# A change to a kernel

A Trainium2 kernel in raw Bass. Each change is traced through the code before it is run; then its result is given, and at the end why.

## The inputs

The reference program's inputs, by name, type and shape:

~~~text
L0_attn_x: float32 [2, 2048, 256]
L0_attn_norm_w: float32 [256]
L0_attn_in_proj_w: float32 [1024, 256]
L0_attn_conv_w: float32 [512, 4]
L0_attn_conv_b: float32 [512]
L0_attn_x_proj_w: float32 [48, 512]
L0_attn_dt_proj_w: float32 [512, 16]
L0_attn_dt_proj_b: float32 [512]
L0_attn_A_log: float32 [512, 16]
L0_attn_D: float32 [512]
L0_attn_out_proj_w: float32 [256, 512]
L0_ffn_w1_w: float32 [1024, 256]
L0_ffn_w1_s: float32 [1024]
L0_ffn_w2_w: float32 [1024, 256]
L0_ffn_w2_s: float32 [1024]
L0_ffn_h1_w: float32 [1024, 1024]
L0_ffn_h1_s: float32 [1024]
L0_ffn_h2_w: float32 [1024, 1024]
L0_ffn_h2_s: float32 [1024]
L0_ffn_w3_w: float32 [256, 1024]
L0_ffn_w3_s: float32 [256]
~~~

## The kernel

This version passes the check below. Parts that the changes do not touch are left out, as marked.

~~~python
from contextlib import ExitStack
import concourse.bass as bass
from concourse import mybir
ALU = mybir.AluOpType
ACT = mybir.ActivationFunctionType
AX = mybir.AxisListType
F32 = mybir.dt.float32
F32R = mybir.dt.float32r
I32 = mybir.dt.int32
P = 128
T = 256
TT = T // P
# ... lines 13 to 15 left out
class Steps:
    def __init__(self, sem, names):
        self.sem, self.names = sem, list(names)
        self.per_chunk = len(self.names)
    def at(self, chunk, name):
        return chunk * self.per_chunk + (2 * self.per_chunk + self.names.index(name) + 1)
    def piece(self, chunk, index):
        return chunk * (16 * self.per_chunk) + index * 16 + (2 * self.per_chunk + 1) * 16
def build(nc, x, in_proj, x_proj, dt_proj, out_proj, w1, w2, h1, h2, w3, cols, w3_s, out):
    B, L, DM = x.shape
    R, DI = dt_proj.shape
    N = (x_proj.shape[1] - R) // 2
# ... lines 28 to 30 left out
    CHUNKS = B * L // T
    PER_SEQ = L // T
    assert B == 2 and PER_SEQ % 2 == 0 and N % 2 == 0 and (DT, KM, HM, TT) == (4, 2, 8, 2) and DM == T
    at, col_at = 0, {}
# ... lines 35 to 39 left out
    x_in = x.rearrange("b (c t p) d -> (b c) p t d", t=TT, p=P)
    x_out = out.rearrange("b (c t p) d -> (b c) p t d", t=TT, p=P)
    ctx = ExitStack()
    with ctx:
# ... lines 44 to 47 left out
        def sem(name):
            return ctx.enter_context(nc.semaphore(name))
# ... lines 50 to 66 left out
        xh = sb("xh", [P, TT, DM])
# ... lines 68 to 77 left out
        hn = e_sp[:, 0:2, :]
        hT = e_sp[:, 2:4, :]
        dtx = xdbl[AT_DT:AT_DT + R, :]
        all_stats = sb("stats", [P, 3, TT, 6])
        hstat, tstat, fstat = (all_stats[:, i, :, :] for i in range(3))
        moments = sb("moments", [P, 3, TT, 2])
        hmv, tmv, fmv = (moments[:, i, :, :] for i in range(3))
# ... lines 85 to 119 left out
        END_PIECES = LAYER_PIECES + TT * HM
        dA = [pb(f"dA{i}", [P, 2, T]) for i in range(2)]
        sT = [pb(f"sT{i}", [P, DI]) for i in range(TT)]
        hP = [pb(f"hP{i}", [P, 2, T]) for i in range(2)]
        fP = [pb(f"fP{i}", [P, 2, T]) for i in range(2)]
# ... lines 125 to 132 stand in the diff
        acc_vec = Steps(sem("acc_vec"), [f"y{t}_{n}" for n in range(N) for t in range(TT)])
        tail_vec = Steps(sem("tail_vec"),
                         ["y_d0", "y_d1", "yz0", "yz1", "o_add", "o_stats", "o_aggr", "x_stats", "x_aggr", "xf_lo"] + [f"b{m}" for i in B_ORDER for m in (2 * i, 2 * i + 1)])
        end_vec = Steps(sem("end_vec"),
                        ["stats", "aggr"])
        head_act = Steps(sem("head_act"),
                         ["hn", "hT", "halo", "u0", "u1", "cbase", "silu0", "silu1",
                          "zs", "dtx", "ct", "v0", "v1", "e", "l", "first_decay"])
        decay_act = Steps(sem("decay_act"), [f"{k}{n}" for n in range(N) for k in ("e01_", "e23_")])
        carry_act = Steps(sem("carry_act"), [f"h{n}" for n in range(N)])
        tail_act = Steps(sem("tail_act"),
# ... lines 144 to 146 left out
        end_act = Steps(sem("end_act"), [f"h2_{m}" for m in range(HM - 1)]
                        + ["gelu2_0", f"h2_{HM - 1}", "gelu2_1", "hi2_0", "hi2_1", "w3", "norm"])
        head_pe = Steps(sem("head_pe"), ["hT", "z0", "z1", "u0", "u1", "xp", "cT", "d0", "d1"])
        turn_pe = Steps(sem("turn_pe"), [f"t{t}_{n}" for n in range(N) for t in range(TT)])
        tail_pe = Steps(sem("tail_pe"),
                        ["yT0", "yT1", "out", "xfT"] + [f"a{i}" for i in range(HM // 2)] + [f"b{i}" for i in B_ORDER]
                        + [f"h1_{m}" for m in range(HM)])
        end_pe = Steps(sem("end_pe"), [f"h2_{m}" for m in range(HM)] + ["w3"])
        head_pool = Steps(sem("head_pool"), ["first_rate", "X"])
        ROOT = ["minus", "w", "h", "g", "s", "sw", "n", "r", "nmr"]
        head_ln = Steps(sem("head_ln"), ["minus", "w1", "v", "w", "h", "g", "s", "sw", "n", "r", "nmr", "mr"])
        tail_ln = Steps(sem("tail_ln"), [f"{s}_{k}" for s in "ox" for k in ROOT])
        end_ln = Steps(sem("end_ln"), ROOT)
        carry_pool = Steps(sem("carry_pool"), ["low", "high"])
        scan_pool = Steps(sem("scan_pool"), [f"{k}{n}" for n in range(N) for k in ("product", "dBu")])
        tail_pool = Steps(sem("tail_pool"), ["x1", "lo0_1", "lo0_0"])
        end_pool = Steps(sem("end_pool"), ["lo1_0", "lo1_1", "lo2_0", "lo2_1", "out", "sum"])
        xh_in = Steps(sem("xh_in"), ["dma"] * 15 + ["landed"])
        xt_in = Steps(sem("xt_in"), ["dma"] * 15 + ["landed"])
        b_stored = Steps(sem("b_stored"), ["dma"] * 15 + ["landed"])
        b_in = [Steps(sem(f"b_in{i}"), range(LOADS // 2)) for i in range(2)]
        out_stored = Steps(sem("out_stored"), ["dma"] * 15 + ["landed"])
        tail_piece_in = Steps(sem("tail_piece_in"), range(TAIL_PIECES))
        tail_piece_used = Steps(sem("tail_piece_used"), range(TAIL_PIECES))
        end_piece_in = Steps(sem("end_piece_in"), range(END_PIECES))
        end_piece_used = Steps(sem("end_piece_used"), range(END_PIECES))
        M = range(HM)
        last_pe = Steps(sem("last_pe"),
# ... lines 175 to 177 left out
        last_act = Steps(sem("last_act"),
# ... lines 179 to 184 left out
        last_vec = Steps(sem("last_vec"),
                         ["y_d0", "y_d1", "yz0", "yz1", "e1_lo6", "e1_lo7", "o_add", "o_stats", "o_aggr", "e2_lo0",
                          "x1", "x_stats", "x_aggr"] + [f"e2_lo{m}" for m in range(1, 7)] + ["xf_lo", "e2_lo7", "ab_p0"]
# ... lines 188 to 191 left out
        last_pool = Steps(sem("last_pool"), ["e1_lo_low", "e1_lo_mid"])
        last_ln = Steps(sem("last_ln"), [f"{s}_{k}" for s in "oxef" for k in ROOT])
        last_stored = sem("last_stored")
        first_vec = Steps(sem("first_vec"),
                          ["x_stats", "x_aggr"] + [f"tap{q}_{k}" for q in range(2) for k in range(CONV - 1)]
                          + ["sum0", "res0", "sum1", "res1", "delta0", "X0", "delta1", "X1"])
        first_act = Steps(sem("first_act"),
                          ["hn", "halo", "hT", "u0", "base0", "u1", "base1", "silu0", "zs0", "silu1", "zs1",
                           "dtx", "v0", "e0", "v1", "e1", "ct", "l0", "l1"])
        first_pe = Steps(sem("first_pe"), ["hT", "u0", "u1", "z0", "z1", "xp", "d0", "d1", "cT"])
# ... lines 202 to 231 left out
        def start(eng, *steps):
            for s in steps:
                eng.sem_inc(s.sem, 2 * s.per_chunk)
        def iterate(engine, body):
            body(0, 0, 0, scan=True, head=True)
            body(1, 1, 1, scan=True, head=True, tail=True)
            for c in range(2, CHUNKS - 1):
                body(c, c % 2, c % 3, scan=True, head=True, tail=True, end=True,
# ... lines 240 to 245 stand in the diff
            return (n + third) % 3
        def slot_before(c, n):
            return (c, n - 3) if n >= 3 else (c - 1, n - 3 + N)
        USES = (["yT0", "yT1", "out"] + [f"h2_{m}" for m in range(HM)] + ["xfT", "w3"] + [f"a{i}" for i in range(HM // 2)]
                + [f"b{i}" for i in B_ORDER] + [f"h1_{m}" for m in range(HM)])
        def ring(par, use):
            return fP[(par + USES.index(use)) % 2]
        def last_reader(c, use, tail=True, end=True):
            def reader(c, name):
                if name[:2] == "yT":
                    return tail_vec, c - 1, f"yz{name[2]}"
                if name == "out":
                    return tail_vec, c - 1, "o_add"
                if name == "xfT":
                    return tail_vec, c - 1, "xf_lo"
# ... lines 261 to 266 left out
                return (tail_act if name[0] == "a" else tail_vec), c - 1, f"{name[0]}{2 * int(name[1:]) + 1}"
            assert len(USES) % 2 == 1
            at = USES.index(use) - 2
            while at >= 0:
                of_end = USES[at] == "w3" or USES[at].startswith("h2")
                if end if of_end else tail:
# ... lines 273 to 275 left out
        LAST = CHUNKS - 1
        def is_last(f):
            return isinstance(f, int) and f == LAST - 1
# ... lines 279 to 303 left out
        def _(sp):
            start(sp, xh_in, xt_in, out_stored, tail_piece_in, end_piece_in)
            sp.sem_inc(tail_piece_in.sem, 30 * TAIL_PIECES)
            sp.sem_inc(end_piece_in.sem, 30 * END_PIECES)
            sp.dma_start(xh[:, :, :], x_in[0]).then_inc(xh_in.sem, 16)
# ... lines 309 to 329 left out
            sp.wait_ge(first_act.sem, first_act.at(0, "hn"))
            sp.dma_start(xh[:, :, :], x_in[1]).then_inc(xh_in.sem, 16)
# ... lines 332 to 341 left out
            def body(c, par, third, scan=False, head=False, tail=False, end=False, prepare=False,
                     seq_start=None, head_seq_start=None):
                if isinstance(c, int) and c == 1:
                    sp.wait_ge(flag_set, 2)
                    some_lo[0] = sp.value_load(some_inexact[0:1, 0:1], min_val=0, max_val=1)
                if end:
                    with sp.If(some_lo[0] != 0):
# ... lines 349 to 352 left out
                                sp.dma_start(piece, tiles_of(h2)[m, q]).then_inc(end_piece_in.sem, 16)
                        for t in range(TT):
                            with sp.Fori(0, HM) as k:
                                sp.wait_ge(end_piece_used.sem,
                                           end_piece_used.at(c - 2, 0) - 1 + LAYER_PIECES + t * HM + k)
                                sp.dma_start(w_piece[:, :], w3.rearrange("(k p) n -> k p n", p=P)[k])\
# ... lines 359 to 364 stand in the diff
                            sp.wait_ge(end_piece_used.sem, end_piece_used.at(c - 2, END_PIECES - 1))
                            sp.wait_ge(tail_piece_used.sem, tail_piece_used.at(c - 1, 0) - 1 + m)
                            sp.dma_start(piece, tiles_of(w1)[m, 0]).then_inc(tail_piece_in.sem, 16)
                        for half in (1, 0):
                            for m in range(HM // 2):
                                sp.wait_ge(tail_piece_used.sem,
# ... lines 371 to 374 left out
                                sp.wait_ge(tail_piece_used.sem,
                                           tail_piece_used.at(c - 1, 2 * HM) - 1 + q + m * pairs)
                                sp.dma_start(piece, tiles_of(h1)[m, q]).then_inc(tail_piece_in.sem, 16)
                    with sp.Else():
                        sp.nop()
# ... lines 380 to 388 stand in the diff
            iterate(sp, body)
            def stream_end(g):
                with sp.Fori(0, HM) as m:
                    for q in range(pairs):
                        sp.wait_ge(tail_piece_used.sem, tail_piece_used.at(g, TAIL_PIECES - 1))
# ... lines 394 to 419 left out
            sp.wait_ge(out_stored.sem, out_stored.at(LAST - 2, "landed"))
            sp.wait_ge(last_stored, 16 * (1 + TT))
        @block.gpsimd
        def _(pool):
# ... lines 424 to 473 left out
            def carry_in(c, half, first):
                rows = slice(half * N // 2, (half + 1) * N // 2)
                def clear():
                    pool.wait_ge(head_act.sem, head_act.at(c, "first_decay"))
# ... lines 478 to 481 left out
                def decayed():
                    pool.wait_ge(head_act.sem, head_act.at(c, "first_decay"))
# ... lines 484 to 487 left out
                if isinstance(first, bool):
# ... lines 489 to 498 left out
            def head_factors(h):
                    w, g, s, m = hsm[:, 4:6, :], hsm[:, 6:8, :], hsm[:, 8:10, :], hsm[:, 10, :]
                    rows = hsm[:, 0:4, :].rearrange("p (a b) t -> p a b t", b=2)
                    pool.tensor_tensor(m, hmv[:, :, 0], minus_one, ALU.mult).then_inc(head_ln.sem, 1)
                    pool.tensor_tensor(w[:, 0, :], hmv[:, :, 1], ln_eps, ALU.add).then_inc(head_ln.sem, 1)
                    pool.tensor_tensor(w[:, 1, :], hmv[:, :, 1], both_scale, ALU.mult).then_inc(head_ln.sem, 1)
                    pool.wait_ge(head_ln.sem, head_ln.at(h, "v"))
                    pool.tensor_tensor(w[:, 1, :], w[:, 1, :], both_eps, ALU.add).then_inc(head_ln.sem, 1)
                    root(head_ln, h, ["w", "h", "g", "s", "sw", "n", "r"], w, g, s, rows[:, :, 0, :])
# ... lines 508 to 516 stand in the diff
                    pool.tensor_tensor(mr[hp][:, :, :], hsm[:, 0:2, :],
                                       zeros[:, 0:2 * TT].rearrange("p (a t) -> p a t", t=TT),
                                       ALU.add).then_inc(head_ln.sem, 1)
                if hs == 28:
                    pool.wait_ge(head_vec.sem, head_vec.at(h, "delta"))
                    pool.wait_ge(carry_pool.sem, carry_pool.at(h - 1, "high"))
# ... lines 523 to 534 left out
            def tail_step(f, fp, hs):
                if hs in (5, 8):
                    s, row = ("o", 0) if hs == 5 else ("x", 6)
                    pool.wait_ge(tail_vec.sem, tail_vec.at(f, f"{s}_aggr"))
                    normal(tail_ln, f, f"{s}_", tmv, tsm, row)
                if hs == 7:
                    pool.wait_ge(tail_act.sem, tail_act.at(f, "o_norm"))
                    pool.wait_ge(out_stored.sem, out_stored.at(f - 2, "landed"))
                    pool.tensor_tensor(x1[fp][:, :, :], xt[:, :, :], o[:, :, :], ALU.add).then_inc(tail_pool.sem, 1)
                if hs == 20:
                    low_part(tail_act, f, "hi0_1", 1).then_inc(tail_pool.sem, 1)
                if hs == 22:
                    low_part(tail_act, f, "hi0_0", 0).then_inc(tail_pool.sem, 1)
            def end_step(g, gp, hs):
# ... lines 549 to 551 left out
                    low_part(end_act, g, f"hi2_{hs - 12}", hs - 12).then_inc(end_pool.sem, 1)
                if hs == 16:
                    pool.wait_ge(end_act.sem, end_act.at(g, "w3"))
                    pool.wait_ge(late_in, 16 * LATE)
                    pool.tensor_tensor(o[:, :, :], o[:, :, :], s_3[:, None, :].broadcast_to([P, TT, DM]),
                                       ALU.mult).then_inc(end_pool.sem, 1)
# ... lines 558 to 564 stand in the diff
                     seq_start=None, head_seq_start=None):
                for hs in range(HALVES):
                    n = hs // 2
                    if scan and hs == 9 and not (isinstance(c, int) and c == 0):
                        carry_in(c, 1, False if seq_start is None else seq_start)
                    if end and hs == 13:
                        end_step(c - 2, par, hs)
                    if tail and hs in (5, 7):
# ... lines 573 to 578 stand in the diff
                        tail_step(c - 1, 1 - par, hs)
                    if head:
                        head_step(c + 1, 1 - par, hs, prepare if head_seq_start is None else head_seq_start)
                    if head and hs >= HALVES - 2:
                        front(c + 1, 1 - par, (third + 1) % 3, hs - (HALVES - 2))
            def wait_first(steps, name):
                pool.wait_ge(steps.sem, steps.at(0, name))
            wait_first(first_vec, "x_aggr")
            head_factors(0)
# ... lines 588 to 599 left out
            for q in range(2):
                wait_first(first_vec, f"X{q}")
# ... lines 602 to 608 left out
            pool.sem_inc(head_pool.sem, head_pool.per_chunk)
            front(0, 0, 0, 1)
            iterate(pool, body)
            for name, rows, dst, free in (("low", slice(0, 4), last_set[0][:, :, :], (tail_vec, "yz1")),
# ... lines 613 to 619 left out
            pool.wait_ge(last_vec.sem, last_vec.at(0, "x_aggr"))
# ... lines 621 to 624 left out
            normal(last_ln, 0, "f_", hmv, hsm, 0)
        @block.tensor
        def _(pe):
# ... lines 628 to 634 left out
            def split_products(dst, w, cols_, hi, lo, ks, used, landed, chunk, piece, second=None):
# ... lines 636 to 638 left out
                for j, i in enumerate(ks if piece is None else range(len(ks))):
# ... lines 640 to 644 left out
                    else:
                        if i % 2 == 0:
                            pe.wait_ge(landed.sem, landed.piece(chunk, piece + i // 2))
# ... lines 648 to 656 left out
            def turn(c, third, n, t):
                if t == 0:
                    pe.wait_ge(scan_vec.sem, scan_vec.at(c, f"d23_{n}"))
                if n > 0:
                    pe.wait_ge(acc_vec.sem, acc_vec.at(c, f"y{t}_{n - 1}"))
                else:
                    pe.wait_ge(acc_vec.sem, acc_vec.at(c - 1, f"y{t}_{N - 1}"))
# ... lines 664 to 675 left out
            def head_step(h, hp, hs):
                if hs == 8:
                    pe.wait_ge(head_act.sem, head_act.at(h, "hn"))
                    pe.wait_ge(head_vec.sem, head_vec.at(h - 1, "delta"))
                    for k in range(KM):
                        for t in range(TT):
                            mm = pe.transpose(hP[0][:, k, t * P:(t + 1) * P], hn[:, t, k * P:(k + 1) * P],
                                              ident[:, :])
                    mm.then_inc(head_pe.sem, 1)
                if 10 <= hs < 14:
                    q = hs - 10
                    if q == 0:
                        pe.wait_ge(head_act.sem, head_act.at(h, "hT"))
                    elif q >= 2:
                        pe.wait_ge(head_vec.sem, head_vec.at(h, ("z0", "z1")[q - 2]))
# ... lines 691 to 695 left out
                if hs == 20:
                    pe.wait_ge(head_act.sem, head_act.at(h, "silu1"))
                    products(hP[1][0:XC, 0, :], lambda k: w_x[:, k, :], lambda k: uc[hp][:, k, :],
                             DT).then_inc(head_pe.sem, 1)
                if hs == 22:
                    pe.wait_ge(head_act.sem, head_act.at(h, "dtx"))
# ... lines 702 to 705 left out
                    for q in range(2):
                        if q == 1:
                            pe.wait_ge(head_act.sem, head_act.at(h, "ct"))
# ... lines 709 to 717 left out
            def branch(f, fp, which, i, stream):
                name = f"{'ab'[which]}{i}"
                if name == "a0":
                    pe.wait_ge(tail_vec.sem, tail_vec.at(f, "xf_lo"))
                steps, chunk, reader = last_reader(f + 1, name)
                pe.wait_ge(steps.sem, steps.at(chunk, reader))
                for t in range(2):
                    m = 2 * i + t
                    mm = split_products(ring(1 - fp, name)[:, t, :], (w_1, w_2)[which], slice(m * P, (m + 1) * P),
                                        xfT_hi, xfT_lo, range(KM), tail_piece_used, tail_piece_in, f,
                                        HM * which + 2 * (B_ORDER.index(i) if which else i) + t if stream else None)
# ... lines 729 to 758 left out
            def hidden2(g, gp, m, stream, tail):
# ... lines 760 to 763 left out
                steps, chunk, name = last_reader(g + 2, f"h2_{m}", tail=tail)
# ... lines 765 to 768 left out
            def last_product(g, gp, stream, tail):
                pe.wait_ge(end_pool.sem, end_pool.at(g, "lo2_0"))
                steps, chunk, name = last_reader(g + 2, "w3", tail=tail)
# ... lines 772 to 790 left out
            def tail_step(f, fp, hs):
                if hs == 2:
                    for i in range(2):
                        steps, chunk, name = last_reader(f + 1, f"yT{i}")
                        pe.wait_ge(steps.sem, steps.at(chunk, name))
                        for t in range(TT):
                            pe.wait_ge(acc_vec.sem, acc_vec.at(f, f"y{t}_{N - 1}"))
# ... lines 798 to 801 left out
                if hs == 3:
                    pe.wait_ge(tail_vec.sem, tail_vec.at(f, "yz1"))
# ... lines 804 to 818 left out
                parts = {15: (0, (0, 1)), 16: (0, (2, 3)), 17: (1, B_ORDER[:2]), 20: (1, B_ORDER[2:])}
# ... lines 820 to 840 left out
            def end_step(g, gp, hs, tail):
                if 3 <= hs < 11:
                    with pe.If(some_lo[0] != 0):
                        hidden2(g, gp, hs - 3, True, tail)
                    with pe.Else():
                        hidden2(g, gp, hs - 3, False, tail)
                if hs == 14:
                    with pe.If(some_lo[0] != 0):
                        last_product(g, gp, True, tail)
                    with pe.Else():
                        last_product(g, gp, False, tail)
            def body(c, par, third, scan=False, head=False, tail=False, end=False, prepare=False,
                     seq_start=None, head_seq_start=None):
                for hs in range(HALVES):
# ... lines 855 to 857 left out
                    if tail and n == 0:
                        turn(c - 1, (third + 2) % 3, N - 1, hs % 2)
                    if tail and hs == 3:
                        tail_step(c - 1, 1 - par, hs)
                    if end:
                        end_step(c - 2, par, hs, tail)
                    if tail and hs != 3:
                        tail_step(c - 1, 1 - par, hs)
                    if head:
# ... lines 867 to 869 left out
                    if isinstance(c, int) and c == 1 and hs == 0:
# ... lines 871 to 877 left out
            wait_first("hn")
            for k in range(KM):
                for t in range(TT):
                    mm = pe.transpose(hP[0][:, k, t * P:(t + 1) * P], hn[:, t, k * P:(k + 1) * P], ident[:, :])
# ... lines 882 to 911 left out
            pe.sem_inc(head_pe.sem, head_pe.per_chunk)
# ... lines 913 to 920 left out
            def streamed(dst, ks, second, used, landed, chunk, piece):
                for k in range(ks):
                    if k % 2 == 0:
                        pe.wait_ge(landed.sem, landed.piece(chunk, piece + k // 2))
# ... lines 925 to 933 left out
            def layer_tile(name, w, m, second, ready, used, landed, chunk, piece):
                dst = last_bank(name)[:, 0, :]
                wait_last(*last_free(name))
                def stream():
# ... lines 938 to 940 left out
                    streamed(dst, HM, second, used, landed, chunk, piece).then_inc(last_pe.sem, 1)
# ... lines 942 to 995 left out
            for i in range(2):
                pe.wait_ge(head_vec.sem, head_vec.at(LAST, "delta"))
                for t in range(TT):
                    pe.wait_ge(acc_vec.sem, acc_vec.at(LAST, f"y{t}_{N - 1}"))
# ... lines 1000 to 1036 left out
        def _(act):
            start(act, first_act, last_act, head_act, decay_act, carry_act, tail_act, end_act, b_stored, b_in[0], b_in[1])
            for landed in b_in:
                act.sem_inc(landed.sem, 30 * (LOADS // 2))
# ... lines 1041 to 1052 left out
            def staging_free(h, buf):
                if isinstance(h, int) and h == 1:
                    act.wait_ge(stage_marked, max(s for s in range(S_COUNT) if STAGE_BUF[s] == buf) + 1)
            def front(c, par, n, half):
# ... lines 1057 to 1059 left out
                if n >= 1:
                    act.wait_ge(scan_vec.sem, scan_vec.at(c, f"{read}{n - 1}"))
                else:
                    act.wait_ge(scan_vec.sem, scan_vec.at(c - 1, f"{read}{N - 1}"))
# ... lines 1064 to 1068 left out
            def keep(c, third, n):
                act.wait_ge(scan_vec.sem, scan_vec.at(c, f"d23_{n}"))
                act.copy(carry[:, n, :], S[slot(third, n)][:, :, T - 1]).then_inc(carry_act.sem, 1)
            def store_B(h, hp):
                act.wait_ge(head_act.sem, head_act.at(h, "dtx"))
                for landed in b_in:
                    act.wait_ge(landed.sem, landed.piece(h - 2, LOADS // 2 - 1))
                act.dma_start(b_rows[hp, :].rearrange("(n t) -> n t", n=N), xdbl[0:N, :]).then_inc(b_stored.sem, 16)
            def load_B(h, hp, q):
                if q == 0:
                    act.wait_ge(b_stored.sem, b_stored.at(h, "landed"))
# ... lines 1080 to 1092 left out
            def halo(h, first):
                ahead, last = u_ext[:, :, 0:CONV - 1], u_ext[:, :, T:T + CONV - 1]
                def clear():
                    act.wait_ge(carry_clear, 2)
                    act.wait_ge(head_vec.sem, head_vec.at(h - 1, "tap2"))
                    act.copy(ahead, zeros[:, :, None].broadcast_to([P, DT, CONV - 1])).then_inc(head_act.sem, 1)
                def shift():
                    act.wait_ge(head_vec.sem, head_vec.at(h - 1, "tap2"))
                    act.copy(ahead, last).then_inc(head_act.sem, 1)
                if isinstance(first, bool):
# ... lines 1103 to 1111 left out
            def head_step(h, hp, hs, first):
                if hs == 6:
                    act.wait_ge(head_ln.sem, head_ln.at(h, "nmr"))
                    normed(hn, xh, hsm, 2).then_inc(head_act.sem, 1)
                if hs == 9:
# ... lines 1117 to 1119 left out
                    a.then_inc(head_act.sem, 1)
                if hs == 10:
                    halo(h, first)
                if hs in (13, 14):
                    q = hs - 13
                    act.wait_ge(head_pe.sem, head_pe.at(h, f"u{q}"))
                    act.copy(u_ext[:, 2 * q:2 * q + 2, CONV - 1:], hP[(q + 1) % 2][:, :, :]).then_inc(head_act.sem, 1)
                if hs == 14:
                    act.wait_ge(head_act.sem, head_act.at(h, "u1"))
# ... lines 1129 to 1132 left out
                    a.then_inc(head_act.sem, 1)
                if hs == 21:
                    act.wait_ge(head_pe.sem, head_pe.at(h, "xp"))
                    act.wait_ge(head_pe.sem, head_pe.at(h - 1, "cT"))
                    act.wait_ge(b_stored.sem, b_stored.at(h - 1, "landed"))
                    act.copy(xdbl[:, :], hP[1][0:XC, 0, :]).then_inc(head_act.sem, 1)
                if hs == 22:
                    store_B(h, hp)
                if hs == 22:
                    act.wait_ge(head_pe.sem, head_pe.at(h, "cT"))
                    act.wait_ge(acc_vec.sem, acc_vec.at(h - 2, f"y{TT - 1}_{N - 1}"))
                    act.copy(CT[hp][:, :, :], hP[1][:, 1, 0:TT * XC].rearrange("p (t n) -> p t n", t=TT)[:, :, AT_C:XC])\
                       .then_inc(head_act.sem, 1)
                if hs in (23, 24):
# ... lines 1147 to 1154 left out
                    a.then_inc(head_act.sem, 1)
                if hs == 24:
                    act.wait_ge(head_act.sem, head_act.at(h, "v1"))
                    for q in range(2):
                        a = act.activation(hP[q][:, :, :], hP[q][:, :, :], ACT.Exp, scale=-1.0)
                    a.then_inc(head_act.sem, 1)
                if hs in (25, 29):
                    load_B(h, hp, (hs - 25) // 4)
                if hs == 28:
                    act.wait_ge(head_pool.sem, head_pool.at(h, "first_rate"))
                    act.activation(first_decay[:, :, :], first_decay[:, :, :], ACT.Exp).then_inc(head_act.sem, 1)
                if hs == 26:
                    act.wait_ge(head_vec.sem, head_vec.at(h, "res"))
                    for q in range(2):
                        a = act.activation(hP[q][:, :, :], hP[q][:, :, :], ACT.Ln, bias=1.0)
                    a.then_inc(head_act.sem, 1)
            def silus(h, hp, f, fp, head, tail):
                if tail:
# ... lines 1173 to 1176 left out
                if head:
                    act.wait_ge(head_vec.sem, head_vec.at(h, "tap2"))
                    staging_free(h, 3)
                    for q in range(2):
                        act.activation(uc[hp][:, 2 * q:2 * q + 2, :], hP[(q + 1) % 2][:, :, :],
                                       ACT.Silu).then_inc(head_act.sem, 1)
                    act.wait_ge(head_vec.sem, head_vec.at(h, "z1"))
                    act.activation(z[hp][:, :, :], z[hp][:, :, :], ACT.Silu).then_inc(head_act.sem, 1)
                act.preload_act_table_set(LN_EXP)
            def tail_step(f, fp, hs):
                if hs == 2:
                    act.wait_ge(xt_in.sem, xt_in.at(f, "landed"))
                    act.wait_ge(end_pool.sem, end_pool.at(f - 2, "sum"))
                    normed(o, xt, mr[fp], 0).then_inc(tail_act.sem, 1)
                if hs == 6:
                    act.wait_ge(tail_ln.sem, tail_ln.at(f, "o_nmr"))
                    normed(o, o, tsm, 0).then_inc(tail_act.sem, 1)
                if hs == 10:
                    act.wait_ge(tail_ln.sem, tail_ln.at(f, "x_nmr"))
                    normed(o, x1[fp], tsm, 6).then_inc(tail_act.sem, 1)
                if hs == 14:
                    act.wait_ge(tail_pe.sem, tail_pe.at(f, "xfT"))
                    act.copy(xfT_hi, ring(1 - fp, "xfT")[:, :, :]).then_inc(tail_act.sem, 1)
                if hs in (16, 17):
                    if hs == 16:
                        act.wait_ge(end_pool.sem, end_pool.at(f - 1, "lo2_1"))
                    for i in (2 * hs - 32, 2 * hs - 31):
                        act.wait_ge(tail_pe.sem, tail_pe.at(f, f"a{i}"))
                        for t in range(2):
# ... lines 1206 to 1215 stand in the diff
                if 25 <= hs < (31 if is_last(f) else 32):
                    m = hs - 25
                    if m == 0:
                        act.wait_ge(tail_pool.sem, tail_pool.at(f, "lo0_0"))
                    scaled(f, tail_act, tail_pe, f"h1_{m}", m, ring(1 - fp, f"h1_{m}"), c_("h1_s", m))
                if hs == 31 and not is_last(f):
                    m = HM - 1
                    gelu(f, tail_act, f"h1_{HM // 2 - 1}", 0)
                    scaled(f, tail_act, tail_pe, f"h1_{m}", m, ring(1 - fp, f"h1_{m}"), c_("h1_s", m))
                    round_half(f, tail_act, "gelu1_0", 0)
                    gelu(f, tail_act, f"h1_{m}", 1)
                    act.preload_act_table_set(LN_EXP)
# ... lines 1228 to 1259 left out
            def body(c, par, third, scan=False, head=False, tail=False, end=False, prepare=False,
                     seq_start=None, head_seq_start=None):
                for hs in range(HALVES):
                    n = hs // 2
                    if head and hs == 24:
                        head_step(c + 1, 1 - par, hs, prepare if head_seq_start is None else head_seq_start)
                    if scan and hs % 2 == 0 and n > 0:
                        keep(c, third, n - 1)
                    if tail and hs == 0:
                        keep(c - 1, (third + 2) % 3, N - 1)
                    if scan and n + 1 < N:
# ... lines 1271 to 1279 stand in the diff
                    if tail and hs == 22:
                        tail_step(c - 1, 1 - par, hs)
                    if scan and hs % 4 == 1 and hs < 24:
                        load_B(c, par, 2 + hs // 4)
                    if hs == 18:
                        silus(c + 1, 1 - par, c - 1, 1 - par, head, tail)
# ... lines 1286 to 1291 left out
            act.wait_ge(xh_in.sem, xh_in.at(0, "landed"))
            act.wait_ge(head_ln.sem, head_ln.at(0, "nmr"))
            normed(hn, xh, hsm, 2).then_inc(first_act.sem, 1)
# ... lines 1295 to 1313 left out
            for q in range(2):
                wait_first(first_vec, f"tap{q}_{CONV - 2}")
# ... lines 1316 to 1339 left out
            for q in range(2):
                wait_first(first_vec, f"res{q}")
# ... lines 1342 to 1345 left out
            act.sem_inc(head_act.sem, head_act.per_chunk)
            for half in range(2):
                wait_first(first_vec, f"delta{half}")
# ... lines 1349 to 1365 left out
            act.wait_ge(xt_in.sem, xt_in.at(LAST, "landed"))
# ... lines 1367 to 1399 left out
            act.preload_act_table_set("gelu_and_others")
            for i, scale in ((1, "h1_s"), (2, "h2_s")):
                wait_last(last_vec, "ab_lo7" if i == 1 else "f1_lo7")
                for m in range(HM):
                    gelu_tile((last_pe.sem, last_pe.at(0, f"f{i}_{m}")), f"f{i}", m,
# ... lines 1405 to 1411 stand in the diff
            def mark_stage(s):
                w, src, k = STAGES[s]
                n = SC // src.shape[1]
                on_pool = s in ON_POOL
                dve.wait_ge(stage_hi[on_pool], sum((i in ON_POOL) == on_pool for i in range(s + 1)))
# ... lines 1417 to 1421 left out
            def stats(steps, c, names, src, stat, mv):
                for t in range(TT):
                    a = dve.bn_stats(stat[:, t, :], src[:, t, :])
                a.then_inc(steps.sem, 1)
                dve.wait_ge(steps.sem, steps.at(c, names[0]))
                dve.memset(gate[:, :], 0.0)
                for t in range(TT):
                    a = dve.bn_aggr(mv[:, t, :], stat[:, t, :])
                a.then_inc(steps.sem, 1)
            def back(c, third, n, half):
# ... lines 1432 to 1438 left out
                a.then_inc(scan_vec.sem, 1)
            def gather(c, par, n, t):
                dve.wait_ge(turn_pe.sem, turn_pe.at(c, f"t{t}_{n}"))
                y, w = acc[:, t, :], CT[par][:, t, n:n + 1]
                if n == 0:
                    dve.wait_ge(head_act.sem, head_act.at(c, "ct"))
                    dve.wait_ge(tail_pe.sem, tail_pe.at(c - 1, "yT1"))
                    a = dve.tensor_scalar(y, sT[t][:, :], w, None, ALU.mult)
                else:
                    dve.wait_ge(acc_vec.sem, acc_vec.at(c, f"y{t}_{n - 1}"))
# ... lines 1449 to 1457 stand in the diff
                    dve.wait_ge(tail_pe.sem, tail_pe.at(h - 2, "out"))
                    for q in range(2):
                        dve.wait_ge(head_pe.sem, head_pe.at(h, f"z{q}"))
                        dve.tensor_scalar(z[hp][:, 2 * q:2 * q + 2, :], hP[(q + 1) % 2][:, :, :], 1.0, None,
                                          ALU.mult).then_inc(head_vec.sem, 1)
                if hs in (15, 16, 17):
                    k = hs - 15
                    if k == 0:
                        dve.wait_ge(head_act.sem, head_act.at(h, "cbase"))
                    else:
                        dve.wait_ge(head_vec.sem, head_vec.at(h, f"tap{k - 1}"))
# ... lines 1469 to 1472 left out
                    a.then_inc(head_vec.sem, 1)
                if hs == 25:
                    dve.wait_ge(head_act.sem, head_act.at(h, "e"))
# ... lines 1476 to 1479 left out
                    a.then_inc(head_vec.sem, 1)
                    dve.wait_ge(head_vec.sem, head_vec.at(h, "sum"))
# ... lines 1482 to 1485 left out
                    a.then_inc(head_vec.sem, 1)
                if hs == 27:
                    dve.wait_ge(head_act.sem, head_act.at(h, "l"))
# ... lines 1489 to 1491 left out
                    a.then_inc(head_vec.sem, 1)
            def split_input(f, fp):
                dve.wait_ge(tail_act.sem, tail_act.at(f, "xf_hi"))
                dve.tensor_tensor(xfT_lo, ring(1 - fp, "xfT")[:, :, :], xfT_hi.bitcast(F32),
                                  ALU.subtract).then_inc(tail_vec.sem, 1)
            def tail_step(f, fp, hs, head):
                if hs == 1:
                    for i in range(2):
                        dve.wait_ge(tail_pe.sem, tail_pe.at(f, f"yT{i}"))
                        for d in (2 * i, 2 * i + 1):
                            y = ring(1 - fp, f"yT{i}")[:, d % 2, :]
                            a = dve.scalar_tensor_tensor(y, uc[fp][:, d, :], c_("D", d), y, ALU.mult, ALU.add)
                        a.then_inc(tail_vec.sem, 1)
                    for i in range(2):
                        dve.wait_ge(tail_vec.sem, tail_vec.at(f, f"y_d{i}"))
                        dve.tensor_tensor(z[fp][:, 2 * i:2 * i + 2, :], ring(1 - fp, f"yT{i}")[:, :, :],
                                          z[fp][:, 2 * i:2 * i + 2, :], ALU.mult).then_inc(tail_vec.sem, 1)
                if hs == 4:
                    dve.wait_ge(tail_act.sem, tail_act.at(f, "o_base"))
# ... lines 1511 to 1524 stand in the diff
                            m = 2 * i + t
                            dve.scalar_tensor_tensor(Rw[:, m, :], ring(1 - fp, f"b{i}")[:, t, :], c_("w2_s", m),
                                                     Rw[:, m, :], ALU.mult, ALU.mult).then_inc(tail_vec.sem, 1)
            def end_step(g, gp, hs):
                if hs == 17:
                    dve.wait_ge(end_pool.sem, end_pool.at(g, "out"))
                    stats(end_vec, g, ("stats", "aggr"), o, fstat, fmv)
            def body(c, par, third, scan=False, head=False, tail=False, end=False, prepare=False,
                     seq_start=None, head_seq_start=None):
                for hs in range(HALVES):
# ... lines 1535 to 1537 left out
                    if hs % 2 == 0:
                        if scan and n >= 2:
                            gather(c, par, n - 2, 1)
                        if tail and n == 0:
                            gather(c - 1, 1 - par, N - 2, 1)
                    else:
                        if scan and n >= 1:
                            gather(c, par, n - 1, 0)
# ... lines 1546 to 1551 stand in the diff
                        end_step(c - 2, par, hs)
                    if tail:
                        tail_step(c - 1, 1 - par, hs, head)
                    if head:
                        head_step(c + 1, 1 - par, hs)
                    for s in stages_at(c, hs, MARK_AT):
                        mark_stage(s)
                    if isinstance(c, int) and c == 0 and hs == HALVES - 1:
# ... lines 1560 to 1566 left out
            dve.wait_ge(xh_in.sem, xh_in.at(0, "landed"))
            stats(first_vec, 0, ("x_stats", "x_aggr"), xh, hstat, hmv)
            for s in range(3):
                mark_stage(s)
            for q in range(2):
                for k in range(CONV - 1):
                    if k == 0:
                        wait_first(first_act, f"base{q}")
                    else:
                        wait_first(first_vec, f"tap{q}_{k - 1}")
# ... lines 1577 to 1581 left out
                    a.then_inc(first_vec.sem, 1)
            for s in range(3, 7):
                mark_stage(s)
            for q in range(2):
                pair = slice(2 * q, 2 * q + 2)
                wait_first(first_act, f"e{q}")
                dve.scalar_tensor_tensor(X[0][:, pair, :], hP[q][:, :, :], 1.0, delta[0][:, pair, :],
                                         ALU.add, ALU.subtract).then_inc(first_vec.sem, 1)
                wait_first(first_vec, f"sum{q}")
                dve.scalar_tensor_tensor(X[0][:, pair, :], X[0][:, pair, :], -1.0, hP[q][:, :, :],
                                         ALU.add, ALU.subtract).then_inc(first_vec.sem, 1)
            for q in range(2):
                pair = slice(2 * q, 2 * q + 2)
                wait_first(first_act, f"l{q}")
                dve.tensor_tensor(delta[0][:, pair, :], hP[q][:, :, :], X[0][:, pair, :],
                                  ALU.subtract).then_inc(first_vec.sem, 1)
                wait_first(first_vec, f"delta{q}")
                dve.tensor_tensor(X[0][:, pair, :], delta[0][:, pair, :], uc[0][:, pair, :],
                                  ALU.mult).then_inc(first_vec.sem, 1)
# ... lines 1601 to 1606 stand in the diff
                dve.wait_ge(steps.sem, steps.at(0, name))
            def low_tile(layer, m, second):
                wait_last(last_act, f"{layer}_h{m}")
                dve.tensor_tensor(last_lo(second, m), Rw[:, m, :], last_hi(second, m).bitcast(F32),
                                  ALU.subtract).then_inc(last_vec.sem, 1)
            def scaled_out(dst, banks, name):
# ... lines 1613 to 1637 left out
            stats(last_vec, 0, ("o_stats", "o_aggr"), o, tstat, tmv)
            low_tile("e2", 0, False)
            wait_last(last_act, "o_norm")
            dve.wait_ge(out_stored.sem, out_stored.at(LAST - 2, "landed"))
            dve.tensor_tensor(x1[1][:, :, :], xt[:, :, :], o[:, :, :], ALU.add).then_inc(last_vec.sem, 1)
            wait_last(last_vec, "x1")
            stats(last_vec, 0, ("x_stats", "x_aggr"), x1[1], tstat, tmv)
# ... lines 1645 to 1662 left out
            stats(last_vec, 0, ("e_stats", "e_aggr"), e_out, fstat, fmv)
# ... lines 1664 to 1678 left out
            stats(last_vec, 0, ("f_stats", "f_aggr"), f_out, hstat, hmv)
# ... lines 1680 to 1714 left out
~~~

## The check

Each version is built for the chip and then run in the instruction-level simulator with its race detector on. The run must end, and the outputs must be finite and agree with the reference within bounds. A version can fail by a data race, a semaphore race, a deadlock, NaN or inf, wrong values, a read of memory that it has not written, or a refusal by the build. The simulator fills memory that was never written with NaN and refuses most reads of bytes that still belong to an earlier tile. The race detector takes semaphore waits and drains, with what follows from them, as order. Queue order serves between TensorE's matmuls and transposes, except in the row-tile case below; on another engine it does not order a compute instruction's write after an earlier compute instruction's read, whatever the distance. It also counts as data races, when nothing orders them, two engines on one PSUM bank and 32-partition quadrant, reads included; two matmuls from different row tiles of one tiling mode into one bank and quadrant; and two Pool instructions in which different Q7 cores both read or both write the same 16 partitions, the cores being counted from each operand's start partition. A wait on an engine's compute instruction covers its earlier compute instructions. Most reads of SBUF or PSUM bytes last written under another tensor's name are refused, padding included.

## Change 1, to the kernel above

~~~diff
--- before.py
+++ after.py
@@ -125,8 +125,9 @@
         def c_(name, i, n=1):
             return col[:, col_at[name] + i:col_at[name] + i + n]
         B_ORDER = [(i + HM // 4) % (HM // 2) for i in range(HM // 2)]
+        ahead_vec = Steps(sem("ahead_vec"), ["x_stats", "x_aggr"])
         head_vec = Steps(sem("head_vec"),
-                         ["x_stats", "x_aggr", "z0", "z1", "tap0", "tap1", "tap2",
+                         ["z0", "z1", "tap0", "tap1", "tap2",
                           "sum", "res", "delta"])
         scan_vec = Steps(sem("scan_vec"),
                          [f"{k}{n}" for n in range(N) for k in ("d01_", "d23_")])
@@ -240,6 +241,8 @@
                      seq_start=(c % PER_SEQ == 0), head_seq_start=((c + 1) % PER_SEQ == 0))
             body(CHUNKS - 1, 1, (CHUNKS - 1) % 3, scan=True, tail=True, end=True)
         HALVES = 2 * N
+        def rows_ahead(c, hs, late):
+            return ([c + 1] if c < 2 and hs == 3 else []) + ([c + 2] if 1 <= c < CHUNKS - 2 and hs == late else [])
         def stages_at(c, hs, table):
             return table.get(hs, ()) if isinstance(c, int) and c == 0 else ()
         def slot(third, n):
@@ -359,6 +362,9 @@
                                   .then_inc(end_piece_in.sem, 16)
                     with sp.Else():
                         sp.nop()
+                if head and c + 2 < CHUNKS:
+                    sp.wait_ge(head_act.sem, head_act.at(c + 1, "hn"))
+                    sp.dma_start(xh[:, :, :], x_in[c + 2]).then_inc(xh_in.sem, 16)
                 if tail:
                     with sp.If(some_lo[0] != 0):
                         with sp.Fori(0, HM) as m:
@@ -380,9 +386,6 @@
                 if end:
                     sp.wait_ge(end_pool.sem, end_pool.at(c - 2, "sum"))
                     sp.dma_start(x_out[c - 2], x1[par][:, :, :]).then_inc(out_stored.sem, 16)
-                if head and not (isinstance(c, int) and c + 2 >= CHUNKS):
-                    sp.wait_ge(head_act.sem, head_act.at(c + 1, "hn"))
-                    sp.dma_start(xh[:, :, :], x_in[c + 2]).then_inc(xh_in.sem, 16)
                 if scan:
                     sp.wait_ge(tail_pool.sem, tail_pool.at(c - 1, "x1"))
                     sp.dma_start(xt[:, :, :], x_in[c]).then_inc(xt_in.sem, 16)
@@ -508,9 +511,6 @@
                     pool.tensor_tensor(rows[:, :, 1, :], m[:, None, :].broadcast_to([P, 2, TT]), rows[:, :, 0, :],
                                        ALU.mult).then_inc(head_ln.sem, 1)
             def head_step(h, hp, hs, first):
-                if hs == 3:
-                    pool.wait_ge(head_vec.sem, head_vec.at(h, "x_aggr"))
-                    head_factors(h)
                 if hs == 4:
                     pool.wait_ge(head_ln.sem, head_ln.at(h, "nmr"))
                     pool.wait_ge(tail_act.sem, tail_act.at(h - 2, "o_base"))
@@ -558,7 +558,7 @@
                 if hs == 18:
                     pool.wait_ge(end_vec.sem, end_vec.at(g, "aggr"))
                     normal(end_ln, g, "", fmv, fsm, 0)
-                if hs == 20:
+                if hs == 21:
                     pool.wait_ge(end_act.sem, end_act.at(g, "norm"))
                     pool.tensor_tensor(x1[gp][:, :, :], x1[gp][:, :, :], o[:, :, :], ALU.add).then_inc(end_pool.sem, 1)
             def body(c, par, third, scan=False, head=False, tail=False, end=False, prepare=False,
@@ -573,6 +573,9 @@
                         tail_step(c - 1, 1 - par, hs)
                     if scan and hs % 2 == 1 and n + 2 < N:
                         front(c, par, third, n + 2)
+                    for h in rows_ahead(c, hs, 20):
+                        pool.wait_ge(ahead_vec.sem, ahead_vec.at(h, "x_aggr"))
+                        head_factors(h)
                     if end and hs != 13:
                         end_step(c - 2, par, hs)
                     if tail and hs not in (5, 7):
@@ -1206,10 +1209,10 @@
                             m = 2 * i + t
                             act.activation(Rw[:, m, :], ring(1 - fp, f"a{i}")[:, t, :], ACT.Copy,
                                            scale=c_("w1_s", m)).then_inc(tail_act.sem, 1)
-                if hs in (20, 22):
-                    half = 1 if hs == 20 else 0
+                if hs in (19, 22):
+                    half = 1 if hs == 19 else 0
                     rows = slice(half * HM // 2, (half + 1) * HM // 2)
-                    if hs == 20:
+                    if hs == 19:
                         act.wait_ge(end_pe.sem, end_pe.at(f - 1, "w3"))
                     act.wait_ge(tail_vec.sem, tail_vec.at(f, f"b{(half + 1) * HM // 2 - 1}"))
                     act.copy(Ghi[:, rows, :], Rw[:, rows, :]).then_inc(tail_act.sem, 1)
@@ -1271,9 +1274,11 @@
                         front(c, par, n + 1, hs % 2)
                     if head and hs >= HALVES - 2:
                         front(c + 1, 1 - par, 0, hs % 2)
+                    if tail and hs == 19:
+                        tail_step(c - 1, 1 - par, hs)
                     if end:
                         end_step(c - 2, par, hs)
-                    if tail and hs != 22:
+                    if tail and hs not in (19, 22):
                         tail_step(c - 1, 1 - par, hs)
                     if head and hs != 24:
                         head_step(c + 1, 1 - par, hs, prepare if head_seq_start is None else head_seq_start)
@@ -1405,7 +1410,7 @@
                               last_bank(f"f{i}_{m}")[:, 0, :], c_(scale, m), i == 2)
         @block.vector
         def _(dve):
-            start(dve, first_vec, last_vec, head_vec, scan_vec, acc_vec, tail_vec, end_vec)
+            start(dve, ahead_vec, first_vec, last_vec, head_vec, scan_vec, acc_vec, tail_vec, end_vec)
             for half in range(2):
                 dve.memset(dA[half][:, :, :], 0.0).then_inc(gaps_zero, 1)
             dve.wait_ge(cols_in, 16)
@@ -1449,9 +1454,6 @@
                     a = dve.scalar_tensor_tensor(y, sT[t][:, :], w, y, ALU.mult, ALU.add)
                 a.then_inc(acc_vec.sem, 1)
             def head_step(h, hp, hs):
-                if hs == 3:
-                    dve.wait_ge(xh_in.sem, xh_in.at(h, "landed"))
-                    stats(head_vec, h, ("x_stats", "x_aggr"), xh, hstat, hmv)
                 if hs == 12:
                     if h == 1:
                         dve.wait_ge(stage_marked, max(s for s in range(S_COUNT) if STAGE_BUF[s] == 6) + 1)
@@ -1511,14 +1513,13 @@
                     dve.wait_ge(tail_pe.sem, tail_pe.at(f, "out"))
                     dve.tensor_tensor(o[:, :, :], ring(1 - fp, "out")[:, :, :], o[:, :, :],
                                       ALU.add).then_inc(tail_vec.sem, 1)
-                if hs == 5:
                     dve.wait_ge(tail_vec.sem, tail_vec.at(f, "o_add"))
                     stats(tail_vec, f, ("o_stats", "o_aggr"), o, tstat, tmv)
                 if hs == 8:
                     dve.wait_ge(tail_pool.sem, tail_pool.at(f, "x1"))
                     stats(tail_vec, f, ("x_stats", "x_aggr"), x1[fp], tstat, tmv)
-                if hs in (19, 21):
-                    for i in B_ORDER[hs - 19:hs - 17]:
+                if hs in (19, 20, 21):
+                    for i in {19: B_ORDER[:2], 20: B_ORDER[2:3], 21: B_ORDER[3:]}[hs]:
                         dve.wait_ge(tail_act.sem, tail_act.at(f, f"silu{2 * i // (HM // 2)}"))
                         dve.wait_ge(tail_pe.sem, tail_pe.at(f, f"b{i}"))
                         for t in range(2):
@@ -1546,6 +1547,9 @@
                         if tail and n == 0:
                             gather(c - 1, 1 - par, N - 1, 0)
                             gather(c - 1, 1 - par, N - 1, 1)
+                    for h in rows_ahead(c, hs, 13):
+                        dve.wait_ge(xh_in.sem, xh_in.at(h, "landed"))
+                        stats(ahead_vec, h, ("x_stats", "x_aggr"), xh, hstat, hmv)
                     if tail and hs == 15:
                         split_input(c - 1, 1 - par)
                     if end:
@@ -1601,6 +1605,7 @@
             for s in range(7, FIRST_BODY):
                 mark_stage(s)
             wait_first(first_vec, "X1")
+            dve.sem_inc(ahead_vec.sem, ahead_vec.per_chunk)
             dve.sem_inc(head_vec.sem, head_vec.per_chunk)
             iterate(dve, body)
             def wait_last(steps, name):
~~~

### Trace

1. Inventory, in diff order.
 - `ahead_vec` is a new semaphore with two steps. `head_vec` drops the same two names, so 10 steps become 8.
 - `rows_ahead(c, hs, late)` is new.
 - SP: the `xh` load moves from after the tail streaming to before it.
 - Pool: `head_factors(h)` leaves `head_step` hs 3 for `rows_ahead(c, hs, 20)`. It touches `hsm`, `hmv` and `head_ln`.
 - Pool: the end sum into `x1[gp]` moves from hs 20 to 21.
 - ACT: the upper `Ghi` copy moves from hs 20 to 19, ahead of `end_step`.
 - DVE: `start` gains `ahead_vec`. The row statistics move to `rows_ahead(c, hs, 13)` (`xh`, `hstat`, `hmv`, `gate`).
 - DVE: the o statistics move from hs 5 to 4. The b products split over hs 19, 20, 21.
 - DVE: one `sem_inc(ahead_vec.sem, 2)` is added before `iterate`.

2. Does every chunk get statistics exactly once, in order? c=0, hs 3 gives h=1. c=1, hs 3 gives h=2, and its late step gives h=3. c=2 gives 4, and so on to c=CHUNKS-3, which gives CHUNKS-1. Body CHUNKS-2 gives none and needs none. Pool and DVE produce the same sequence.

3. Semaphore counts. `ahead_vec` holds 4 after `start` and 6 after the added increment. `at(1,"x_stats")` = 2+4+0+1 = 7 and `x_aggr` = 8, which match the next two increments. `head_vec` holds 16, then 24, and `at(1,"z0")` = 8+16+1 = 25. Only DVE increments either, so each value has one source. `head_ln` still gets 11 increments from `head_factors(h)` and then `mr(h)`: in c=1, factors(2) at hs 3, mr(2) at hs 4, factors(3) at hs 20; then mr(3) in c=2 at hs 4.

4. `xh` overwritten too early? SP does `wait_ge(head_act.sem, head_act.at(c + 1, "hn"))`, then loads `x_in[c+2]`. ACT's hn(c+1) waited for `head_ln` nmr(c+1), which followed Pool's wait for x_aggr(c+1). Both readers of the old `xh` are done. The load still happens exactly for c+2 < CHUNKS.

5. `hmv` and `hstat` are rewritten by DVE at hs 13 of body c. Might Pool still be reading the old moments? DVE waits for `xh_in.at(c+2,"landed")`, issued after hn(c+1), which follows nmr(c+1) and so Pool's reads of `hmv`. The same chain covers DVE's own `bn_aggr` read of `hstat`. For c=1, h=2 runs at hs 3, hn(2) at hs 6, h=3 at hs 13. The chain holds there too.

6. `hsm` is rewritten at Pool hs 20. ACT's reader is `normed(hn, xh, hsm, 2)` for c+1, ordered through x_aggr(c+2), xh_in(c+2) and SP's wait for hn(c+1). Pool's own reader is the `mr` copy at hs 4, and queue order does not protect a write after a read. That copy also needs a completion: ACT hn(c+1) waits only for nmr, one step before mr. Every late step has tail=True, however, so `normal(tail_ln, ...)` runs at hs 5 and 8. The next lines touching those products wait: at hs 7 Pool waits for `o_norm`, which waited for `tail_ln` `o_nmr`, a Pool increment issued after the mr copy. A wait on an engine's compute instruction covers its earlier compute instructions, so the copy is complete. At c=0 and c=1, hs 3 keeps its old place, after the earlier body or after the prologue.

7. `gate` memset: each one follows a wait on that call's own stats step, issued after the previous memset, so that write is covered.

8. Does DVE's wait at hs 13 close a cycle? With `some_lo` = 0, SP needs only hn(c+1) from ACT hs 6, which rests on factors made a body earlier, or at hs 3 in c=1. For c=1 the flag is set after DVE body 0. That closes.

9. With streaming, SP first runs the end section of body c. The last w3 piece waits for marks from PE's `last_product` at hs 14, so xh(c+2) comes after most of PE hs 14 while DVE stands at hs 13. What does PE need up to there?
 - By the pattern of `turn` and `gather`, turn(c, 6, 0) needs `d23_6` and `y0_5`. Gather(5, 0) stands above `rows_ahead` in DVE hs 13. `back` stands in the left-out lines 1535 to 1537, also above.
 - PE head steps at hs 12 and 13 need z0 and z1, from DVE hs 12.
 - `last_product` needs `lo2_0`, and presumably `lo2_1`. Pool makes them at hs 12 and 13, with the hs 13 one ahead of `front`.
 - They need ACT's `hi2_0` and `hi2_1`. ACT's front at hs 13 needs `d23_6`, available. ACT's front at hs 14 (n=8, half 0) would need `d01_7`, which is behind DVE's stall. So `hi2_1` must be issued by ACT hs 13. That line is left out. PE produces h2_7 at hs 10, and Pool asks for the values at hs 12 and 13, which agrees with ACT issuing them by then. No printed line makes a cycle.

10. SP's tail streaming now stands behind hn(c+1). PE's first use of tail pieces is at hs 15, while hn is at ACT hs 6 and needs no tail piece. No cycle there.

11. ACT hs 19 waits for `tail_vec` b7. `B_ORDER` = [2,3,0,1], so DVE hs 19 makes b4 to b7. It also waits for end_pe w3 (PE hs 14). DVE hs 19 needs PE b2 and b3 (PE hs 17) and silu (ACT hs 18). The `Ghi` rows were last read by the w3 product, which is waited for. `hi0_1` still precedes `hi0_0`.

12. DVE hs 20 takes i=0 and hs 21 takes i=1. PE hs 20 makes both; their bank readers are b5 and b7, from DVE hs 19. PE's turn at hs 20 needs `y0_8` and `d23_9`, both from DVE hs 19 by the same pattern. ACT hs 22 waits for b3, from DVE hs 21. The increment order is still b4..b7, b0..b3.

13. DVE hs 4: the stats follow a wait on `o_add`. `tmv` was last read by Pool's x_ factors of the previous tail, ordered through ACT's xf, PE's products and DVE's later waits. Pool x1 still comes after o_norm.

14. Pool sum at hs 21: it waits for `norm`. Its readers are SP's store and ACT's o_base at hs 2 of the next body. "out" at hs 16 still precedes it. At hs 20 the factors precede `low_part`, and they need only DVE hs 13.

15. Operands are the old ones, so legality is unchanged. One semaphore is added; the visible ones stay far below 256.

16. Weighing: the riskiest access is the early rewrite of `hsm` and `hmv`. It is closed by SP's wait on `head_act.at(c + 1, "hn")` and, for the mr copy, by Pool's hs 7 wait on `o_norm`. The remaining doubt is the streamed path around hs 13 and 14, where ACT's lines are left out. The forecast is a pass.

Verdict before the run: it passes the check (chance of passing: 80 in 100).

### Result

The version passed the check. It also gave the right result on a Trainium2 chip.

## Why change 1 passed

A near version deadlocked:

~~~text
DeadlockException: Deadlock detected!
simulate(): machine quiescent with 36 timeline(s) still parked — deadlock:
  core 0 I-104: parked on SemWait { wait: SyncWait { sync_type: semaphore, id: 157, ant_name: Some("stage_marked"), wait_mode: sem_ge_imm, wait_value: Some(13), wait_reg: None }, receive_overhead_ns: 0 }
  core 0 I-26441: parked on SemWait { wait: SyncWait { sync_type: semaphore, id: 102, ant_name: Some("scan_vec"), wait_mode: sem_ge_imm, wait_value: Some(69), wait_reg: None }, receive_overhead_ns: 8 }
[cut]
~~~

From that version to this one:

~~~diff
--- before.py
+++ after.py
@@ -1411,5 +1411,5 @@
         @block.vector
         def _(dve):
-            start(dve, first_vec, last_vec, head_vec, scan_vec, acc_vec, tail_vec, end_vec)
+            start(dve, ahead_vec, first_vec, last_vec, head_vec, scan_vec, acc_vec, tail_vec, end_vec)
             for half in range(2):
                 dve.memset(dA[half][:, :, :], 0.0).then_inc(gaps_zero, 1)
~~~

The easiest place to break was the new semaphore's starting value. `at` returns `chunk * self.per_chunk + (2 * self.per_chunk + ...)`, so every awaited value carries a base of two chunks. For `ahead_vec`, with two steps, `start` supplies 4 and `dve.sem_inc(ahead_vec.sem, ahead_vec.per_chunk)` raises it to 6. In body 0 at hs 3, `rows_ahead` gives h=1. The statistics raise it to 7, exactly what `dve.wait_ge(steps.sem, steps.at(c, names[0]))` awaits, and `x_aggr` gives 8.

The near version differs only in leaving `ahead_vec` out of the `start` call. The count is then 2 before `iterate` and 3 after `bn_stats`, while DVE waits for 7. Only DVE raises this semaphore, so it parks on its own wait.

The message fits. `HALVES = 2 * N` and hs up to 31 give N=16, so `scan_vec` has 32 steps and base 64, and 69 is `d01_2` of chunk 0, due at hs 4. The wait on `stage_marked` for 13 is likely a stage mark that DVE would issue after the stall. The printed part does not show DVE's own wait. The rule, that an increment must reach the awaited value, comes from the code; the message confirms the halt.

The trace in hindsight. Step 3 decided it: 4 after `start`, 6 after the added increment, then 7 and 8, with DVE the only source. That is the count the near version breaks.

One statement is false. Step 14 says of the Pool sum into `x1[gp]`: "Its readers are SP's store and ACT's o_base". `normed(o, xt, mr[fp], 0)` reads `xt` and writes `o`; its wait on `sum` protects Pool's read of `o`, so of those two only the store reads the sum.

Step 9 rested on left-out lines: the place of `back` and of ACT's `hi2_1`. Steps 9 and 12 also inferred the places of the `turn` calls with `scan` and of `back`, which are left out; the `gather` calls are printed. The pass shows no deadlock on the path that was run; whether `some_lo` made the streamed path run is not printed, so that doubt stays open.

To carry over. When steps move to a new counting semaphore whose awaited values include a base offset, check that the engine's start call and any skipped-chunk increment both cover it, and compute the first wait against the count it can reach.
